# A change to a kernel

A Trainium2 kernel in raw Bass. Each change is traced through the code before it is run; then its result is given, and at the end why.

## The inputs

From the reference program:

~~~python
kernel_name = 'mk_seq_postln_d2_jaxref_r8_9cd775'
~~~

The reference program's inputs, by name, type and shape:

~~~text
L0_attn_x: float32 [1, 2048, 128]
L0_attn_Q_w: float32 [16, 128, 64]
L0_attn_Q_b: float32 [16, 64]
L0_attn_K_w: float32 [16, 128, 64]
L0_attn_K_b: float32 [16, 64]
L0_attn_V_w: float32 [16, 128, 64]
L0_attn_V_b: float32 [16, 64]
L0_attn_O_w: float32 [16, 64, 128]
L0_attn_O_b: float32 [128]
L0_ffn_w1_w: float32 [512, 128]
L0_ffn_w1_s: float32 [512]
L0_ffn_w2_w: float32 [512, 128]
L0_ffn_w2_s: float32 [512]
L0_ffn_h1_w: float32 [512, 512]
L0_ffn_h1_s: float32 [512]
L0_ffn_h2_w: float32 [512, 512]
L0_ffn_h2_s: float32 [512]
L0_ffn_w3_w: float32 [128, 512]
L0_ffn_w3_s: float32 [128]
L1_attn_wq: float32 [128, 128]
L1_attn_bq: float32 [128]
L1_attn_wk: float32 [128, 128]
L1_attn_bk: float32 [128]
L1_attn_wv: float32 [128, 128]
L1_attn_bv: float32 [128]
L1_attn_wo: float32 [128, 128]
L1_attn_bo: float32 [128]
L1_attn_wfq: float32 [128, 128]
L1_attn_bfq: float32 [128]
L1_attn_wfg: float32 [128, 128]
L1_attn_bfg: float32 [128]
L1_attn_up: float32 [16, 1, 8]
L1_attn_uz: float32 [16, 1, 8]
L1_ffn_W: float32 [128, 128]
L1_ffn_b: float32 [128]
L1_ffn_lora_down: float32 [4, 100]
L1_ffn_lora_up: float32 [50, 4]
L1_ffn_down_aux: float32 [100, 128]
L1_ffn_up_aux: float32 [128, 50]
~~~

## The kernel

This version passes the check below. Parts that the changes do not touch are left out, as marked.

~~~python
import math
from contextlib import ExitStack
import numpy as np
import concourse.bass as bass
from concourse import mybir
F32 = mybir.dt.float32
F16 = mybir.dt.float16
BF16 = mybir.dt.bfloat16
I32 = mybir.dt.int32
ALU = mybir.AluOpType
ACT = mybir.ActivationFunctionType
AX = mybir.AxisListType
P = 128
S = 2048
DM = 128
NT = S // P
QC = 512
# ... lines 18 to 27 left out
def build(nc, a, out):
# ... lines 29 to 32 left out
    xt = persist.enter_context(nc.sbuf_tensor("xt", [P, S], F32))
    yt = persist.enter_context(nc.sbuf_tensor("yt", [P, S], F32))
    ident = persist.enter_context(nc.sbuf_tensor("ident", [P, P], F32))
# ... lines 36 to 45 left out
    with ExitStack() as ctx:
        def sb(name, shape, dt=F32):
            return ctx.enter_context(nc.sbuf_tensor(name, shape, dt))
        def psum(name, shape, dt=F32):
            return ctx.enter_context(nc.psum_tensor(name, shape, dt))
        def sem(name):
            return ctx.enter_context(nc.semaphore(name))
# ... lines 53 to 95 left out
        ps_e = psum("ps_e", [P, 2, 2, QC])
# ... lines 97 to 169 left out
        def width(b):
# ... lines 171 to 282 left out
        def _(pool):
            pool.memset(ident[:, :], 0.0).then_inc(s_cst, 1)
            pool.memset(ahead[:, :], 0.0).then_inc(s_cst, 1)
            pool.wait_ge(s_cst, 2)
            pool.affine_select(out=ident[:, :], in_=ident[:, :], compare_op=ALU.not_equal, fill=1.0,
# ... lines 288 to 298 left out
            pool.tensor_copy(ident16[:, :], ident[:, :]).then_inc(s_id, 1)
            for g in range(4):
# ... lines 301 to 303 left out
                pool.tensor_copy(x_part[:, g, 0, :], xt[:, g * QC:(g + 1) * QC]).then_inc(s_hx, 1)
                pool.wait_ge(s_hx, g + 1)
                pool.tensor_tensor(x_part[:, g, 1, :], xt[:, g * QC:(g + 1) * QC], x_part[:, g, 0, :], ALU.subtract).then_inc(s_xs, 1)
# ... lines 307 to 382 left out
        def _(act):
# ... lines 384 to 386 left out
            for g in (1, 3):
                act.wait_ge(s_xt, g + 1)
                act.activation(xt[:, g * QC:(g + 1) * QC], x_bank(g), ACT.Copy).then_inc(s_xtc[g], 1)
            act.wait_ge(s_ld0["k"], 32)
            act.wait_ge(s_ld0["q"], 32)
            for i in range(8):
                n, c = "kq"[i % 2], i // 2
                act.wait_ge(s_pj, i + 1)
                act.activation(hi[n][:, 0, c * QC:(c + 1) * QC], ps_e[:, i % 4 // 2, i % 2], ACT.Identity,
                               bias=(bk if n == "k" else bq)[:, 0:1]).then_inc(s_pjh, 1)
            for g in range(4):
                act.wait_ge(s_pj, 9 + g)
                act.activation(v[:, 0, 4 * g:4 * g + 4, :].rearrange("p t d -> p (t d)"), ps_e[:, g // 2, g % 2], ACT.Copy)\
                    .then_inc(s_pjv, 1)
            def exps(turn):
# ... lines 402 to 409 left out
                act.activation(probs[:, turn % RING, :, o:], ps_e[:, turn % 2, :, o:], ACT.Exp, scale=1.0 / math.sqrt(D0))\
# ... lines 411 to 437 left out
            def empty(op):
# ... lines 439 to 447 left out
                elif kind == "v":
# ... lines 449 to 454 left out
                elif kind == "wt":
# ... lines 456 to 473 left out
        def _(pe):
            def proj(out, p, i):
                n, c = "kq"[i % 2], i // 2
                if p == 0:
# ... lines 478 to 480 left out
                    return pe.matmul(out, w, xt[:, c * QC:(c + 1) * QC], start=True, stop=True)
# ... lines 482 to 490 left out
            def values(out, p, g):
# ... lines 492 to 495 left out
                for t in range(4):
                    tokens = slice(t * P, (t + 1) * P)
                    if p == 0:
                        mm = pe.matmul(out[:, tokens], xt[:, (4 * g + t) * P:(4 * g + t + 1) * P],
# ... lines 500 to 505 left out
            def max_products(b):
                u, t, c = BLOCKS[b]
                p, qc = divmod(u, NQ)
                w = width(b)
# ... lines 510 to 518 left out
            def use_y(op):
# ... lines 520 to 524 left out
                if kind == "mt":
                    pe.wait_ge(s_rm, i + 1)
                    last = pe.transpose(ps_y[0:16, 0:P], rowmax[:, :, :, :].rearrange("p h r t -> p (h r t)"), ident[:, :])
                elif kind == "qk":
                    last = proj(ps_y[:, :], *divmod(i, 8))
                elif kind == "v":
                    last = values(ps_y, *divmod(i, 4))
                elif kind == "wt":
# ... lines 533 to 539 left out
                elif kind == "bound":
# ... lines 541 to 546 left out
                elif kind == "sum":
# ... lines 548 to 553 left out
                elif i + 1 == NU:
# ... lines 555 to 564 left out
            def scores(turn, xs):
# ... lines 566 to 570 left out
                out = ps_e[:, turn % 2]
# ... lines 572 to 591 left out
            def maxima(turn, first):
                u, kt = TURNS[turn]
                o = off(u % NQ, kt)
                for h in range(2):
                    row = 64 * h + 32 * first
                    mm = pe.matmul(ps_e[:, turn % 2, h, o:], negone[row:row + 2, :], mrow[row:row + 2, u % 4, o:],
# ... lines 598 to 617 left out
            def x_features(g):
                pe.wait_ge(s_ldx[g], 16)
                for t in range(4):
                    tr = pe.transpose(x_bank(g)[:, t * P:(t + 1) * P], x_sb[:, 4 * g + t, :], ident[:, :])
                tr.then_inc(s_xt, 1)
            def first_proj(i):
# ... lines 624 to 627 left out
                proj(ps_e[:, i % 4 // 2, i % 2], 0, i).then_inc(s_pj, 1)
            def first_values(g):
                pe.wait_ge(s_pjl, 5 + g)
                values(ps_e[:, g // 2, g % 2], 0, g).then_inc(s_pj, 1)
# ... lines 632 to 676 left out
        def _(dve):
            for g in (0, 2):
                dve.wait_ge(s_xt, g + 1)
                dve.tensor_copy(xt[:, g * QC:(g + 1) * QC], x_bank(g)).then_inc(s_xtc[g], 1)
# ... lines 681 to 683 left out
            def first_low(i):
# ... lines 685 to 687 left out
                dve.scalar_tensor_tensor(lo[n][:, 0, cols], ps_e[:, i % 4 // 2, i % 2], (bk if n == "k" else bq)[:, 0:1],
                                         hi[n][:, 0, cols], ALU.add, ALU.subtract).then_inc(s_pjl, 1)
            def take_max(n, b):
                u, t, c = BLOCKS[b]
                dve.wait_ge(s_xp, n + 1)
                w = width(b)
# ... lines 694 to 710 left out
            def empty(op):
# ... lines 712 to 720 left out
                elif kind == "qk":
# ... lines 722 to 727 left out
                elif kind == "bound":
                    dve.wait_ge(s_yp, n + 1)
                    dve.reduce_sum(total[:, :], ps_y[:, 0:6 * NH].rearrange("p (r o) -> p r o", o=NH), AX.X).then_inc(s_yf, 1)
                elif kind == "sum":
# ... lines 732 to 735 left out
                elif kind == "yo":
# ... lines 737 to 755 left out
            def first_sums():
# ... lines 757 to 761 left out
                dve.tensor_scalar(yt[:, :], xt[:, :], obias[:, 0:1], None, ALU.add).then_inc(s_yi, 1)
            def mask_scores(turn):
                u, kt = TURNS[turn]
                if MASKED[turn]:
# ... lines 766 to 768 left out
                    x = ps_e[:, turn % 2, :, o:o + w]
# ... lines 770 to 787 left out
    NC = 4
    KB = S // NC
# ... lines 790 to 801 left out
    gd = nc.dram_tensor("w_rows", (R_M - R_W1, NC, NQ, H1, QC), BF16, kind="Internal").ap()
# ... lines 803 to 840 left out
    with ExitStack() as ctx:
        def sb(name, shape, dt=F32):
            return ctx.enter_context(nc.sbuf_tensor(name, shape, dt))
        def psum(name, shape, dt=F32):
            return ctx.enter_context(nc.psum_tensor(name, shape, dt))
        def sem(name):
            return ctx.enter_context(nc.semaphore(name))
# ... lines 848 to 882 left out
        uu = sb("uu", [P, NC, JB])
        f1 = sb("f1", [P, NC, JB])
        f0 = sb("f0", [P, NC, JB])
        gparts = {n: sb(f"parts_{n}", [P, 3, m, JB], BF16) for n, m in (("a", 1), ("w1", NC), ("w0", NC))}
# ... lines 887 to 1017 left out
        def _(pool):
# ... lines 1019 to 1027 left out
            def features_low(c):
                pool.wait_ge(s_tf, T_AT["n0", c] + 2)
                pool.wait_ge(s_xh, c + 1)
                pool.tensor_tensor(x_part[:, 1, :], xt[:, CHUNK[c]], x_part[:, 0, :], ALU.subtract).then_inc(s_xl, 1)
# ... lines 1032 to 1050 left out
            pool.tensor_copy(identb[:, :], ident[:, :])
# ... lines 1052 to 1066 left out
        def _(pe):
            def to_tokens(norm, c):
# ... lines 1069 to 1073 left out
                for t in range(4):
                    tr = pe.transpose(ps_t[:, t * P:(t + 1) * P], yt[:, (4 * c + t) * P:(4 * c + t + 1) * P], ident[:, :])
                tr.then_inc(s_tp, 1)
            def to_features(norm, c):
                pe.wait_ge(s_tf, T_AT[norm, c] + 1)
                for t in range(4):
                    tr = pe.transpose(ps_t[:, t * P:(t + 1) * P], xn[:, t, :] if norm == "n0" else x1t[:, 4 * c + t, :], ident[:, :])
# ... lines 1081 to 1137 left out
            def project(kind, c):
# ... lines 1139 to 1142 left out
                elif kind == "f":
# ... lines 1144 to 1149 left out
                if kind == "v":
                    for t in range(4):
                        mm = pe.matmul(out[:, t * P:(t + 1) * P], xt[:, (4 * c + t) * P:(4 * c + t + 1) * P],
                                       w1["wv"][:, :], start=True, stop=True)
                elif kind == "f":
                    mm = pe.matmul(out[:, :], w1["wfq"][:, :], mq[:, c % 2], start=True, stop=True)
                else:
                    mm = pe.matmul(out[:, :], w1["wq" if kind == "q" else "wk"][:, :], xt[:, CHUNK[c]], start=True, stop=True)
                mm.then_inc(s_jp, 1)
            def keep_busy(bank, times):
                for _ in range(times):
                    pe.matmul(bank[:, :], ident[:, :], xt[:, CHUNK[0]], start=True, stop=True)
# ... lines 1162 to 1194 left out
            keep_busy(ps_g[0], 1)
            to_tokens("n1", c)
            keep_busy(ps_g[0], 4)
# ... lines 1198 to 1216 left out
            keep_busy(ps_t, 15)
        @block.scalar
        def _(act):
# ... lines 1220 to 1222 left out
            def features_out(norm, c):
# ... lines 1224 to 1228 left out
                act.activation(xt[:, CHUNK[c]], ps_t[:, :], ACT.Copy).then_inc(s_tf, 1)
# ... lines 1230 to 1235 left out
            def gelu(c, k, o):
# ... lines 1237 to 1245 left out
                elif n == 0:
# ... lines 1247 to 1251 left out
            def projected(kind, c):
# ... lines 1253 to 1257 left out
                elif kind == "k":
# ... lines 1259 to 1311 left out
        def _(dve):
# ... lines 1313 to 1352 left out
            def residual(c):
                m = U_W[c, NH]
                dve.wait_ge(s_u, m + 1)
                dve.scalar_tensor_tensor(yt[:, CHUNK[c]], ps_u[m % 2][:, :], sc["w3"][:, 0:1], xt[:, CHUNK[c]],
# ... lines 1357 to 1447 left out
            for c in range(NC):
# ... lines 1449 to 1451 left out
            dve.scalar_tensor_tensor(f1[:, :, :], uu[:, :, :], -2.0, na[:, :, :].to_broadcast([P, NC, JB]), ALU.mult, ALU.mult)\
# ... lines 1453 to 1464 left out
    with ExitStack() as ctx:
        def sb(name, shape, dt):
            return ctx.enter_context(nc.sbuf_tensor(name, shape, dt))
        def psum(name, shape, dt=F32):
            return ctx.enter_context(nc.psum_tensor(name, shape, dt))
        def sem(name):
            return ctx.enter_context(nc.semaphore(name))
# ... lines 1472 to 1474 left out
        BU = HG * 4 * NC
# ... lines 1476 to 1502 left out
        ps_e = psum("ps_e1", [P, 2, 2, QC])
# ... lines 1504 to 1518 left out
        s_lp = sem("s_lp")
        s_lc = sem("s_lc")
# ... lines 1521 to 1531 left out
        STEPS = (("ct", 0), ("ct", 1), ("wo", 0), ("wo", 1), ("xt", 0), ("xt", 1), ("ct", 2), ("ff", 0), ("wo", 2),
                 ("ff", 1), ("xt", 2), ("ff", 2), ("ct", 3), ("wo", 3), ("xt", 3), ("ff", 3))
        PE_SLOT = {(0, 1): ("wo", 0), (0, 3): ("wo", 1), (2, 1): ("xt", 0), (2, 3): ("xt", 1), (3, 1): ("ct", 2),
                   (3, 3): ("ff", 0), (4, 1): ("wo", 2), (4, 3): ("ff", 1), (6, 1): ("xt", 2), (7, 1): ("ff", 2)}
# ... lines 1536 to 1570 left out
        DIFF = {b: n for n, b in enumerate([b for b in range(2 * NC, BU + LEAD) if b % 2 == 0] +
                                           [b for b in range(BU + LEAD, NU * BU) if b % (2 * NC) == 0])}
# ... lines 1573 to 1669 left out
        def _(act):
            def exps(e):
# ... lines 1672 to 1675 left out
                act.activation(probs[:, HG * (turn % 2) + hh], ps_e[:, e % 2], ACT.Exp).then_inc(s_ex, 1)
# ... lines 1677 to 1682 left out
            def copy_step(kind, c):
                k, m = STEP[kind, c]
                act.wait_ge(s_bp[k], m + 1)
                act.activation(ct[:, c % 2] if kind == "ct" else xt[:, c * QC:(c + 1) * QC], ps_r[:, k, :],
# ... lines 1687 to 1694 left out
            def weights_out(step):
                if step == 0:
                    for n, (dst, rows, cols) in enumerate(((w_t, P, DM), (ua_t, UD, P), (lu_t, RANK, UD), (ld_t, DD, RANK))):
                        act.wait_ge(s_lp, n + 1)
                        act.activation(dst[:, :], ps_e[0:rows, n // 2, n % 2, 0:cols], ACT.Copy).then_inc(s_lc, 1)
# ... lines 1700 to 1703 left out
                act.activation(dst[:, :], ps_e[0:rows, n // 2, n % 2, P:2 * P], ACT.Copy).then_inc(s_lc, 1)
# ... lines 1705 to 1723 left out
            copy_step("xt", 3)
        @block.tensor
        def _(pe):
            def max_block(out, b):
                u, n = divmod(b, BU)
                (hh, t), k = divmod(n // NC, 4), n % NC
# ... lines 1730 to 1733 left out
                if b in DIFF:
                    if b == 2 * NC:
                        pe.wait_ge(s_z, 16 * 2 * (64 - R_M))
                    if b == 2 * NC or b % (NQ * BU) == 0:
# ... lines 1738 to 1744 left out
            def ring(op):
# ... lines 1746 to 1750 left out
                elif kind == "mt":
                    pe.wait_ge(s_mhl, i + 1)
                    last = pe.transpose(ps_r[:, k, :].bitcast(BF16)[0:16 * HG, 0:P],
                                        maxhl[:, :, :, :].rearrange("p r c n -> p (r c n)"), identb[:, :])
                else:
                    pe.wait_ge(s_oc, i + 1)
                    for t in range(4):
                        last = pe.transpose(ps_r[:, k, t * P:(t + 1) * P], pv_raw[:, i % 2, t * P:(t + 1) * P], ident[:, :])
                last.then_inc(s_bp[k], 1)
            def scores(turn, hh):
                u, at = divmod(turn, TU)
                e = HG * turn + hh
                if at == 0 and hh == 0:
                    pe.wait_ge(s_mrd[u % 2], 32 * (u // 2 + 1))
                if e >= 2:
                    pe.wait_ge(s_ex, e - 1)
                for j in range(2):
                    mm = pe.matmul(ps_e[:, e % 2, j], krows[64 * j:64 * j + R_END, u // NQ % 2, hh, at * P:(at + 1) * P],
                                   qrows[64 * j:64 * j + R_END, u % 3, at * P // KB, hh, :], start=True, stop=True)
                mm.then_inc(s_st, 1)
            def pv(turn, j, first, last):
                u, at = divmod(turn, TU)
                pe.wait_ge(s_ex, HG * turn + HG)
                if at == 0 and j == 0 and u > 0:
                    pe.wait_ge(s_oc, u)
                for hh in range(HG):
                    mm = pe.matmul(ps_o[32 * hh:32 * hh + D1 + 1, first:last], v1[:, TU * j + at, HG * (u // NQ) + hh, :],
                                   probs[:, HG * (turn % 2) + hh, j, first:last], start=at == 0 and j == 0,
                                   stop=at == TU - 1 and j == 1, skip_group_check=True)
                if last == QC:
                    mm.then_inc(s_pv, 1)
            def pv_part(turn, hh):
                if turn < 0:
                    return
                if turn % TU == 0:
                    if hh == 1:
                        pv(turn, 0, 0, QC)
                    elif hh > 1:
                        pv(turn, 1, QC // 2 * (hh - 2), QC // 2 * (hh - 1))
                else:
                    pv(turn, hh // 2, QC // 2 * (hh % 2), QC // 2 * (hh % 2 + 1))
            def weight_step(n):
                if n == 0:
                    pe.wait_ge(s_ew, 128)
                    for i, (name, rows, cols) in enumerate((("w", P, DM), ("ua", P, UD), ("lu", UD, RANK), ("ld", RANK, DD))):
                        pe.transpose(ps_e[0:cols, i // 2, i % 2, 0:rows], end_w[name][:, :], ident[0:rows, 0:rows])\
                            .then_inc(s_lp, 1)
                    return
                pe.wait_ge(s_lc, 3 + n)
                lhs, rhs = ((ld_t, end_w["da"]), (lu_t, inner), (outer, ua_t))[n - 1]
                rows = (RANK, UD, P)[n - 1]
                pe.matmul(ps_e[0:rows, (n - 1) // 2, (n - 1) % 2, P:2 * P], lhs[:, :], rhs[:, :], start=True, stop=True)\
                    .then_inc(s_lp, 1)
            def copied(kind, c):
                k, m = STEP[kind, c]
                pe.wait_ge(s_bf[k], m + 1)
            def step(kind, c):
                bank, index = STEP[kind, c]
                out = ps_r[:, bank, :]
                pe.wait_ge(s_bf[bank], index)
                if kind == "ct":
                    k, m = RING_AT["fin", NU - NQ + c]
                    pe.wait_ge(s_bf[k], m + 1)
                elif kind == "wo":
                    copied("ct", c)
                elif kind == "ff":
                    copied("xt", c)
                    if c == 0:
                        pe.wait_ge(s_wt, 1)
                for t in range(4):
                    tile = out[:, t * P:(t + 1) * P]
                    if kind == "ct":
                        mm = pe.transpose(tile, ctxt[:, 4 * c + t, :], ident[:, :])
                    elif kind == "wo":
                        mm = pe.matmul(tile, ct[:, c % 2, t * P:(t + 1) * P], end_w["wo"][:, :], start=True, stop=True)
                    elif kind == "xt":
                        pe.wait_ge(s_nx, 4 * c + t + 1)
                        mm = pe.transpose(tile, x_sb[:, 4 * c + t, :], ident[:, :])
                    else:
                        mm = pe.matmul(tile, xt[:, (4 * c + t) * P:(4 * c + t + 1) * P], w_t[:, :], start=True, stop=True)
# ... lines 1831 to 1838 stand in the diff
            pe.wait_ge(s_cv, 1)
            for turn, ops in enumerate(TURNS):
                rest = list(ops)
                for hh in range(HG):
                    scores(turn, hh)
                    for op in rest[:1]:
                        ring(op)
                    pv_part(turn - 1, hh)
                    for op in rest[1:2]:
                        ring(op)
                    rest = rest[2:]
                    if turn >= (NU - 1) * TU and (turn % TU, hh) in PE_SLOT:
                        step(*PE_SLOT[turn % TU, hh])
                for op in rest:
                    ring(op)
                if turn == (NU - 1) * TU - 1:
                    step("ct", 0)
                    step("ct", 1)
            for j in range(2):
                pv(NU * TU - 1, j, 0, QC)
            ring(LAST)
            for kind in ("ct", "wo", "xt", "ff"):
                step(kind, NQ - 1)
        @block.vector
        def _(dve):
            dve.memset(ps_o[:, :], 0.0).then_inc(s_cv, 1)
            dve.memset(maxpart[:, :], -3e38).then_inc(s_cv, 1)
            def split_max(u):
                for k in range(3):
                    dve.wait_ge(s_bf[k], UNIT_END[u][k])
                if u >= 1:
                    k, m = RING_AT["mt", u - 1]
                    dve.wait_ge(s_bp[k], m + 1)
                dve.reduce_max(rowmax[:, :], maxpart[:, BU * (u % 2):BU * (u % 2) + BU].rearrange("p (n c) -> p n c", c=NC), AX.X)\
                    .then_inc(s_rm, 1)
                dve.wait_ge(s_rm, 2 * u + 1)
                peak = rowmax[:, :].rearrange("p (a n) -> p a n", a=1).to_broadcast([P, 2, HG * 4])
                dve.tensor_scalar(maxhl[:, 0], peak, HEADROOM, None, ALU.add).then_inc(s_rm, 1)
                dve.wait_ge(s_rm, 2 * u + 2)
                dve.scalar_tensor_tensor(maxhl[:, 1], peak, HEADROOM, maxhl[:, 0], ALU.add, ALU.subtract)\
                    .then_inc(s_mhl, 1)
            def ring(op):
                kind, i, k, m = op
                if kind == "max" and i in DIFF:
                    return
                dve.wait_ge(s_bp[k], m + 1)
                if kind == "max" and i in DIFF_OF:
                    at, n = i % (2 * BU), DIFF_OF[i]
                    k1, m1 = RING_OF[i - 1]
                    dve.wait_ge(s_bf[k1], m1 + 1)
                    if n >= 2:
                        k2, m2 = RING_OF[JOINS[n - 2]]
                        dve.wait_ge(s_bf[k2], m2 + 1)
                    dve.tensor_tensor_reduce(out=larger[:, n % 2, :], in0=ps_r[:, k, :], in1=over[:, n % 2, :], scale=1.0, scalar=-3e38,
                                             op0=ALU.add, op1=ALU.max, accum_out=maxpart[:, at:at + 1]).then_inc(s_bf[k], 1)
                elif kind == "max":
                    at = i % (2 * BU)
                    dve.reduce_max(maxpart[:, at:at + 1], ps_r[:, k, :], AX.X).then_inc(s_bf[k], 1)
                elif kind == "mt":
                    if i >= 2:
                        dve.wait_ge(s_mrd[i % 2], 32 * (i // 2))
                    dve.tensor_copy(maxrow[:, i % 2, :], ps_r[:, k, :].bitcast(BF16)[0:16 * HG, 0:P]).then_inc(s_bf[k], 1)
                else:
                    g, qc = divmod(i, NQ)
                    x = ps_r[:, k, :].rearrange("p (t h c) -> p t h c", h=HG, c=32)
                    if i >= 1:
                        k1, m1 = RING_AT["fin", i - 1]
                        dve.wait_ge(s_bf[k1], m1 + 1)
                    dve.reciprocal(rden[:, :, :, :], x[:, :, :, D1:D1 + 1]).then_inc(s_rd, 1)
                    dve.wait_ge(s_rd, i + 1)
                    dve.tensor_tensor(ctxt[:, 4 * qc:4 * qc + 4, 32 * g:32 * g + 32]
                                      .rearrange("p t (h d) -> p t h d", d=D1), x[:, :, :, 0:D1],
                                      rden[:, :, :, :].to_broadcast([P, 4, HG, D1]), ALU.mult).then_inc(s_bf[k], 1)
            linked = [0]
            def link(ins):
                linked[0] += 1
                ins.then_inc(s_dv, 1)
                dve.wait_ge(s_dv, linked[0])
            def copy_step(kind, c):
                k, m = STEP[kind, c]
# ... lines 1919 to 1922 left out
                dve.tensor_copy(ct[:, c % 2] if kind == "ct" else xt[:, c * QC:(c + 1) * QC], ps_r[:, k, :]).then_inc(s_bf[k], 1)
            def statistics(kind, c):
# ... lines 1925 to 1928 left out
                else:
                    dve.wait_ge(s_rb, c + 1)
                    k1, n1 = STEP["xt", c]
# ... lines 1932 to 1972 left out
            copy_step("xt", 0)
            normalize("wo", 1)
            copy_step("xt", 1)
# ... lines 1976 to 1982 left out
            copy_step("xt", 2)
# ... lines 1984 to 2006 left out
~~~

## The check

Each version is built for the chip and then run in the instruction-level simulator with its race detector on. The run must end, and the outputs must be finite and agree with the reference within bounds. A version can fail by a data race, a semaphore race, a deadlock, NaN or inf, wrong values, a read of memory that it has not written, or a refusal by the build. The simulator fills memory that was never written with NaN and refuses most reads of bytes that still belong to an earlier tile.

## Change 1, to the kernel above

~~~diff
--- before.py
+++ after.py
@@ -1831,8 +1831,12 @@
                 mm.then_inc(s_bp[bank], 1)
             for _ in range(3):
                 pe.matmul(ps_e[:, 1, 1, :], ident[:, :], xt[:, 0:QC], start=True, stop=True)
+            def keep_busy(width):
+                pe.matmul(ps_e[:, 1, 1, QC - width:QC], ident[:, :], xt[:, 0:width], start=True, stop=True)
             for n, op in enumerate(BEFORE):
                 ring(op)
+                if n < 2 * NC:
+                    keep_busy(2 * P)
                 if n in (8, 16, 24, 32):
                     weight_step(n // 8 - 1)
             pe.wait_ge(s_lc, 7)
~~~

### Trace

1. The diff has two parts.
   - It adds a helper `keep_busy(width)` inside the third section's tensor-engine function. The helper issues one matmul from `ident` and `xt[:, 0:width]` into `ps_e[:, 1, 1, QC - width:QC]`, with `start=True, stop=True` and no increment.
   - In the `BEFORE` loop it calls `keep_busy(2 * P)` after `ring(op)` and before the weight step, for trips with `n < 2 * NC`. It touches PSUM bank (1,1) of `ps_e`, `ident` and `xt`. No semaphore or allocation changes.

2. Operands. 2 * P = 256, so the output is `ps_e[:, 1, 1, 256:512]`. `ps_e` is `[P, 2, 2, QC]` with QC = 512, so one (i, j) pair is 512 fp32 words, which is one 2 KiB bank. The output holds 256 columns inside that bank. The moving operand `xt[:, 0:256]` is [128, 256] and `ident[:, :]` is [128, 128], both F32. K = 128 and M = 128 match. The three existing matmuls have the same form at 512 columns. The shapes are legal.

3. Names. The helper's `width` is a parameter, so an outer `width` does not matter. The second section's `keep_busy(bank, times)` sits in another engine function. `NC = 4` is printed at the indent of the enclosing code. Lines 1472 to 1474 are left out, but nothing printed rebinds it. It also fits `KB = S // NC` = 512, one bank of keys. So the guard is n < 8.

4. Does the added matmul meet the weight steps in bank (1,1)? The sequence by hand:
   - n = 0: `ring(op)`, then the matmul into columns 256:512.
   - n = 4: the same.
   - n = 7: the last added matmul.
   - n = 8: 8 < 8 is false, so none is issued; `weight_step(0)` runs. Its i = 3 transpose writes `ps_e[0:DD, 1, 1, 0:RANK]`.
   - n = 16, 24, 32: weight steps 1 to 3, whose outputs are in banks (0,0), (0,1) and (1,0), columns 128:256. No added matmul is near them.

5. Does the scalar engine read bank (1,1) while an added matmul writes it? That would be a PSUM collision even on disjoint columns. The only printed scalar read there before the scores is `act.wait_ge(s_lp, n + 1)` with n = 3, then `ps_e[0:rows, 1, 1, 0:cols]`. `s_lp` reaches 4 only at the fourth transpose of `weight_step(0)`, issued at n = 8. The Trainium skill's TensorE page states that matmuls start and complete in program order, so all eight added matmuls have finished before that increment. The boundary is tight (n = 7 against n = 8), yet it holds. The `s_lp` line orders the pair.

6. Accumulation state. Each added matmul has `start=True`, which clears the bits of the whole bank on the written quadrants, as the skill's PSUM page says. Is a group open in bank (1,1) then? `ring` targets `ps_r`, `pv` targets `ps_o`, and neither is this bank. The scores open and close their groups in one matmul each and come after the loop. No partial sum is lost.

7. Later use of the bank. `scores(0, 1)` has e = 1 and writes `ps_e[:, 1, j]` with `start=True`, full width, after `pe.wait_ge(s_lc, 7)` and behind the added matmuls on the same queue. The leftover columns 256:512 are overwritten before `exps` reads them, so the throwaway product reaches no output.

8. Reads of `xt`. Are the bytes written, and does a later write overtake the read? The preceding dummy matmul reads `xt[:, 0:QC]`, a superset, from the second section's `features_out`. In this section the printed writers of `xt` are the `copy_step("xt", c)` calls. The scalar form prints `act.wait_ge(s_bp[k], m + 1)`. The vector form's wait is in left-out lines 1919 to 1922, but its data comes from `ps_r`, filled by `step("xt", c)`, which the tensor engine issues in the last unit. That bump follows the added reads in tensor order. No printed early writer of `xt` exists; left-out scalar, vector or pool lines cannot be settled here. `ident` is only read in the printed part of this section.

9. Waits. The added matmul waits on nothing and increments nothing, so no count shifts: `s_lp` still ends at 7, `s_bp` and `s_bf` are unchanged. It cannot extend a wait cycle; it only delays later tensor work.

10. Weighing: the riskiest access is the n = 7 write into bank (1,1) just before the scalar copies of that bank. It is closed by `act.wait_ge(s_lp, n + 1)` together with in-order matmul completion. The early `xt` reads precede every printed overwrite. No fault is found, and the forecast is that the version passes.

Verdict before the run: it passes the check (chance of passing: 91 in 100).

### Result

The version passed the check. It also gave the right result on a Trainium2 chip.

## Why change 1 passed

A near version failed with a data race:

~~~text
PsumBankConflict: PSUM bank conflict (core 0): Activation READ(ps_e1) and the earlier PE WRITE(ps_e1) both use PSUM bank 3, partitions 0-31, and nothing orders them: the earlier instruction is PE instruction #5553 and engine Activation is only synchronized with PE instructions through #5551.
Prior Instruction I-15804 :  PE Matmult out=[dt.float32@ps_e1_set+1920:[[2048, 128], [1, 128]]] in=[dt.float32@xt_set:[[2048, 128], [1, 128]], dt.float32@ident_set:[[128, 128], [1, 128]]] start_tensor_calc=True stop_tensor_calc=True tile_size=(128, 128) tile_position=(0, 0) 
[cut]
~~~

From that version to this one:

~~~diff
--- before.py
+++ after.py
@@ -1838,6 +1838,4 @@
                 if n < 2 * NC:
                     keep_busy(2 * P)
-                elif n % 4 == 1:
-                    keep_busy(P)
                 if n in (8, 16, 24, 32):
                     weight_step(n // 8 - 1)
~~~

The weak spot is PSUM bank 3, `ps_e[:, 1, 1]`. `weight_step(0)`, after `ring(op)` at n = 8, transposes the fourth weight into it. The scalar engine copies it out after `act.wait_ge(s_lp, n + 1)` with n = 3, so after `s_lp` reaches 4. The guard `if n < 2 * NC:` stops the added matmuls at n = 7. They therefore precede that transpose on the tensor queue, and the skill's TensorE page says matmuls complete in program order, so the copy's wait covers them.

The near version kept `elif n % 4 == 1:` with `keep_busy(P)`. Its first such trip is n = 9, after the transposes. Its output starts at element 1024 + 512 + 384 = 1920, the message's `ps_e1_set+1920`. `s_lp` = 4 says nothing of that later matmul: the message has Activation synchronized only through #5551, with the write at #5553. The copy is likely the `ld_t` one and the write the n = 9 trip; the message names the bank but neither line.

The columns differ (384:512 against 0:RANK), but the deciding rule, from the message and the skill's PSUM page, is that two engines on one bank and quadrant must be ordered.

The trace in hindsight. Step 5 decided it: n = 7 is the last added write, n = 8 the transposes, and `s_lp` = 4 covers both. Recounted: eight trips (0 to 7), weight steps at 8, 16, 24 and 32, `s_lp` ending at 4 + 3 = 7, columns 256:512. 

Step 6's "`ring` targets `ps_r`" rests partly on left-out lines for the "max" kind; the printed vector reads of `ps_r` support it. Step 8 left unseen writers of `xt` open, and step 3 left open a rebinding of `NC`. The pass shows no simulator-visible fault from either, and the chip run gave the right result.

To carry over. When filler matmuls write a scratch PSUM bank, find the other engine's next read of that bank and check that the last filler precedes the tensor instruction whose increment releases the read; disjoint columns do not help.
